# A change to a kernel

A Trainium2 kernel in raw Bass. Each change is traced through the code before it is run; then its result is given, and at the end why.

## The inputs

From the reference program:

~~~python
kernel_name = 'mk_macaron_d1_jaxref_r4_7463c1'
~~~

The reference program's inputs, by name, type and shape:

~~~text
L0_attn_x: float32 [4, 1024, 256]
L0_attn_Wq: float32 [256, 256]
L0_attn_bq: float32 [256]
L0_attn_Wk: float32 [256, 256]
L0_attn_bk: float32 [256]
L0_attn_Wv: float32 [256, 256]
L0_attn_bv: float32 [256]
L0_attn_Wo: float32 [256, 256]
L0_attn_bo: float32 [256]
L0_attn_J_attn: float32 [16, 16, 16]
L0_attn_lambda_attn: float32 []
L0_ffn_Wg: float32 [256, 8]
L0_ffn_W_in: float32 [8, 256, 1024]
L0_ffn_W_out: float32 [8, 512, 256]
~~~

## The kernel

This version passes the check below. Parts that the changes do not touch are left out, as marked.

~~~python
from contextlib import ExitStack
import concourse.bass as bass
from concourse import mybir
F32 = mybir.dt.float32
F32R = mybir.dt.float32r
BF16 = mybir.dt.bfloat16
I32 = mybir.dt.int32
ALU = mybir.AluOpType
ACT = mybir.ActivationFunctionType
AX = mybir.AxisListType
P = 128
BATCH, SEQ, D = 4, 1024, 256
TOK = BATCH * SEQ
NT = TOK // P
KD = D // P
EXP, TOPK, FF = 8, 2, 512
CAP = 1280
ST = CAP // P
# ... lines 19 to 21 left out
ROW = 264
LN_EPS = 1e-5
CHUNKS = [(0, 512), (512, 512), (1024, 256)]
class Kit:
# ... lines 26 to 33 left out
    def part(self, eng):
# ... lines 35 to 43 left out
    def sems_until(self, ctx, prefix, names):
        some = [ctx.enter_context(self.nc.semaphore(f"{prefix}_{n}")) for n in names.split()]
# ... lines 46 to 51 left out
    def sem(self, name):
        return self.ctx.enter_context(self.nc.semaphore(name))
# ... lines 54 to 67 left out
    link.done = 0
# ... lines 69 to 86 left out
        "stats": kit.sb("stats", [P, NT, 6]),
# ... lines 88 to 90 left out
HEADS, HD = 16, 16
GH = 4
NG = HEADS // GH
HP = 32
HV = HD + 1
PACK = 6 * HD
KT = SEQ // P
QC = 512
def tile_stats(nc, c, t):
    return nc.vector.bn_stats(c["stats"][:].rearrange("p t s -> p (t s)")[:, bass.ds(t * 6, 6)], c["x"][:, bass.ds(t * D, D)])
def load_x(kit, c, sp, x_dram):
    xv = x_dram.rearrange("(t p) d -> p t d", p=P)
    n = NT // 4
    for q in range(4):
        sp.dma_start(c["x"][:, q * n * D:(q + 1) * n * D].rearrange("p (t d) -> p t d", d=D),
                     xv[:, q * n:(q + 1) * n, :]).then_inc(c["x_in"][q], 16)
def clear_aside(c, sp, sum_dram):
    sp.wait_ge(c["blank_ready"], 1)
    for q in range(2):
        sp.dma_start(sum_dram[TOK + q * CAP // 2:TOK + (q + 1) * CAP // 2, :].rearrange("(p j) c -> p (j c)", p=P), c["blank"][:]).then_inc(c["zeroed"], 16)
def build_constants(kit, c, pool, link):
    nc = kit.nc
    nc.gpsimd.memset(c["blank"][:], 0.0).then_inc(c["blank_ready"], 1)
# ... lines 114 to 116 left out
    link(nc.gpsimd.affine_select(out=c["ident"][:], in_=c["ident"][:], compare_op=ALU.not_equal, fill=1.0,
                                 base=0, pattern=[[-1, P]], channel_multiplier=1))
    link(nc.gpsimd.affine_select(out=c["before_bf"][:], in_=c["before_bf"][:], compare_op=ALU.is_ge, fill=0.0,
                                 base=-1, pattern=[[1, P]], channel_multiplier=-1))
    link(nc.gpsimd.affine_select(out=c["mask"][:, QC - P:], in_=c["mask"][:, QC - P:], compare_op=ALU.is_ge,
                                 fill=MASKED, base=0, pattern=[[-1, P]], channel_multiplier=1))
    link(nc.gpsimd.iota(c["rank_i"][:], pattern=[[-1, EXP]], base=EXP, channel_multiplier=0))
    link(nc.gpsimd.tensor_copy(c["rank"][:], c["rank_i"][:]))
    link(nc.gpsimd.affine_select(out=c["before_tile"][:], in_=c["before_tile"][:], compare_op=ALU.is_ge, fill=0.0,
                                 base=-1, pattern=[[1, NK]], channel_multiplier=-1))
    link(nc.gpsimd.iota(c["spots_i"][:], pattern=[[1, P]], base=0, channel_multiplier=0))
    link(nc.gpsimd.tensor_copy(c["spots"][:], c["spots_i"][:]))
    link(nc.gpsimd.iota(c["lane_i"][:], pattern=[[0, 1]], base=0, channel_multiplier=1))
    link(nc.gpsimd.tensor_copy(c["lane"][:], c["lane_i"][:]))
# ... lines 131 to 137 stand in the diff
    link(nc.vector.tensor_scalar(mean, mean, 0.5, None, ALU.mult))
    link(nc.vector.tensor_tensor(a, me, mo, ALU.subtract))
    link(nc.vector.tensor_tensor(a, a, a, ALU.mult))
# ... lines 141 to 146 stand in the diff
    link(nc.vector.tensor_tensor(b, b, ve, ALU.mult))
    link(nc.vector.tensor_scalar(b, b, -0.5, 1.5, ALU.mult, ALU.add))
    link(nc.vector.tensor_tensor(rstd, a, b, ALU.mult))
NIN, NOUT = KD * 2 * FF, KF * D
W_PARTS = [(z * NIN // 2, (z + 1) * NIN // 2) for z in range(2)] + [(NIN, NIN + NOUT)]
def expert_weights(kit, ctx, r):
    sb = lambda n, dt=F32: kit.sb(f"e{r}_{n}", [P, NIN + NOUT], dt, ctx)
    whole = lambda n: kit.sb(f"e{r}_{n}", [P, SLOTS], I32, ctx)
    return {"raw": sb("w_raw"), "hi": [sb(f"w_hi{u}", F32R) for u in range(2)], "lo": [sb(f"w_lo{u}", F32R) for u in range(2)],
# ... lines 156 to 161 left out
def gather_slots(pool, held, xn_dram, e, j):
    at = e * ST + j
    pool.indirect_dma_start(held["slots"][e % 2][:, j * ROW:(j + 1) * ROW], None, xn_dram,
                            bass.IndirectOffsetOnAxis(ap=held["token"][:, at:at + 1], axis=0)).then_inc(held["slots_in"][e % 2][chunk_of(j)], 16)
# ... lines 166 to 171 left out
def route(kit, c, r, x_dram, wg_dram, w_in_dram, w_out_dram, xn_dram, sum_dram, held):
    nc, x, wg = kit.nc, c["x"], c["wg"]
    CH, G = 2, NT // 4
    U = NT // CH
    PIECES = 4
    N = NK // PIECES
    HALVES = [slice(0, U), slice(U, NT)] if r == 0 else [slice(0, NT)]
    with ExitStack() as ctx:
        sb = lambda n, s, dt=F32: kit.sb(f"r{r}_{n}", s, dt, ctx)
        ps = lambda n, s: kit.ps(f"r{r}_{n}", s, ctx)
        mean, rstd = sb("mean", [P, NT]), sb("rstd", [P, NT])
        tmp = [sb(f"tmp{i}", [P, NT]) for i in range(3)]
# ... lines 184 to 206 left out
        stats_done = kit.sem(f"r{r}_stats_done")
# ... lines 208 to 211 left out
        with nc.Block() as block:
# ... lines 213 to 239 left out
                for j in range(FIRST_TILES):
                    gather_slots(nc.gpsimd, held, xn_dram, 0, j)
            @block.vector
# ... lines 243 to 250 stand in the diff
                for part, tiles in enumerate(HALVES):
                    if r == 0:
                        for t in range(NT)[tiles]:
                            if t % (NT // 4) == 0:
                                dve.wait_ge(c["x_in"][t // (NT // 4)], 16)
                            tile_stats(nc, c, t).then_inc(stats_done, 1)
                        dve.wait_ge(stats_done, tiles.stop)
                    normalize(tiles, part)
                dve.wait_ge(c["made"], 1)
                def choose(i):
                    tiles = slice(i * U, (i + 1) * U)
# ... lines 262 to 278 left out
                    nc.vector.tensor_copy(hot_bf[:, :, tiles, :], hot[:, :, tiles, :]).then_inc(hot_ready, 1)
# ... lines 280 to 340 left out
            def _(act):
                if r == 0:
                    nc.scalar.dma_start(c["wg"][:], wg_dram.rearrange("(k p) e -> p k e", p=P)).then_inc(c["wg_in"], 16)
                def roots(part):
                    tiles = HALVES[part]
# ... lines 346 to 352 left out
                def taken(g):
                    act.wait_ge(lgT_done, g + 1)
                    if g >= 2:
                        act.wait_ge(logits_done, g - 1)
                    nc.scalar.copy(lgT[g % 2][:], lgT_ps[0:EXP, :]).then_inc(lgT_ready, 1)
# ... lines 358 to 448 left out
def experts(kit, c, r, w_in_dram, w_out_dram, xn_dram, sum_dram, held, out_dram):
    nc = kit.nc
    with ExitStack() as ctx:
        sb = lambda n, s, dt=F32: kit.sb(f"e{r}_{n}", s, dt, ctx)
        ps = lambda n, s: kit.ps(f"e{r}_{n}", s, ctx)
        w_raw, w_hi, w_lo = held["raw"], held["hi"], held["lo"]
# ... lines 455 to 466 left out
        o_ps = [ps(f"o{u}", [P, 512]) for u in range(2)]
# ... lines 468 to 485 left out
        with nc.Block() as block:
# ... lines 487 to 497 left out
            def _(pool):
                last_row = nc.gpsimd.to_reg(TOK + CAP - 1)
                def send(e, ci):
                    c0, n = CHUNKS[ci]
                    for j in range(c0 // P, (c0 + n) // P):
                        pool.wait_ge(res_ready, e * ST + j + 1 + RES0)
                        kit.part(pool)
                        at = e * ST + j
# ... lines 506 to 641 left out
            def _(pe):
                pe.sem_inc(s_lo_done, 1)
                pe.sem_inc(res_ready, RES0)
                def transposes(e, u, tile, ci):
# ... lines 646 to 648 left out
                    for j in range(n // P):
                        for k in range(KD):
                            at = (c0 // P + j) * ROW + k * P
# ... lines 652 to 706 left out
U_HALF = QC // P
FIRST_LATER = SEQ // QC
ALL_HALVES = BATCH * SEQ // QC
def projections(kit, ctx, w):
    sb = lambda n, s, dt=F32: kit.sb(f"q_{n}", s, dt, ctx)
    proj = {"w": w, "loads": 3 + 2 * KD + 2 + 1,
            "hi": sb("w_hi", [P, PROJ_W + KD * P], F32R), "lo": sb("w_lo", [P, PROJ_W + KD * P], F32R),
            "bias": sb("bias", [P, 3, KD]), "mean": sb("mean", [P, NT]), "rstd": sb("rstd", [P, NT]),
            "vals": sb("vals", [P, NG, U_HALF, GH, HV]),
            "tq_hi": sb("tq_hi", [P, QC], F32R), "tq_lo": sb("tq_lo", [P, QC], F32R),
            "bv": sb("bv", [P, D]), "lam": sb("lam", [P, 1])}
    proj["in"], proj["split"] = kit.sems("q", "w_in w_split")
    proj["x_in"] = kit.sems("q_x_in", "0 1 2 3")
    return proj
def wt(a, m, k, e0, n):
    return a[:, (m * KD + k) * D + e0:(m * KD + k) * D + e0 + n]
# ... lines 723 to 725 left out
HALF, OUTS = GH * HD, 2 * 16
# ... lines 727 to 739 left out
def load_projections(eng, proj):
    w, loaded = proj["w"], proj["in"]
# ... lines 742 to 751 left out
def load_group(eng, group, packs, v_dram, gi, sem):
    qp, kp, vg = group
    rows = packs.rearrange("n a (r j) c -> n (a r) (j c)", j=GH)[bass.ds(gi, 1), :, :]
    for t, to, at, n in ((qp, 0, 0, 4 * HD), (qp, 4 * HD, 0, 2 * HD), (kp, 0, 4 * HD, 2 * HD), (kp, 2 * HD, 4 * HD, 4 * HD)):
        eng.dma_start(t[to:to + n, :, :].rearrange("p j c -> p (j c)").bitcast(F32),
                      rows[:, at:at + n, :].rearrange("o p c -> (o p) c")).then_inc(sem, 16)
    eng.dma_start(vg[:].rearrange("p t h c -> p (t h c)"), v_dram[gi, :, :, :].rearrange("p t c -> p (t c)")).then_inc(sem, 16)
# ... lines 759 to 762 left out
def project(kit, c, passing, proj, sum_dram, packs, v_dram, group, group_in):
    nc, x = kit.nc, c["x"]
    U = QC // P
    with ExitStack() as ctx:
        sb = lambda n, s, dt=F32: kit.sb(f"q_{n}", s, dt, ctx)
        ps = lambda n, s: kit.ps(f"q_{n}", s, ctx)
        mean, rstd, vals, raw = proj["mean"], proj["rstd"], proj["vals"], proj["raw"]
        tmp = [sb(f"tmp{i}", [P, NT]) for i in range(3)]
        w_hi, w_lo, bias, bv, lam = (proj[n] for n in ("hi", "lo", "bias", "bv", "lam"))
        stage = [sb(f"stage{u}", [P, D]) for u in range(U)]
        x_hi, x_lo = ([sb(f"{n}{u}", [P, KD, QC], F32R) for u in range(2)] for n in ("x_hi", "x_lo"))
        full = {n: [sb(f"{n}{u}", [P, QC]) for u in range(KD)] for n in ("q", "tq", "t", "k", "tk")}
        tq_hi, tq_lo = ([proj[n], sb(f"{n}1", [P, QC], F32R)] for n in ("tq_hi", "tq_lo"))
# ... lines 776 to 779 left out
        v_ps = [ps(f"v{u}", [P, QC]) for u in range(2)]
        (stats_done, v_ready, root_ready, root_done, normed, tposed, x_hi_done, x_lo_done,
         y_done, full_done, hi_done, lo_done, tq_rest, t_done, t_read, v_done, v_read, v_out, pool_lo) = kit.sems_until(
# ... lines 783 to 788 stand in the diff
            @block.sync
            def _(sp):
                rows = lambda a: a.rearrange("p (t d) -> p t d", d=D)
                def reload(b):
                    sp.dma_start(rows(x[:])[:, b * BT:(b + 1) * BT, :],
                                 sum_dram[b * SEQ:(b + 1) * SEQ, :].rearrange("(t p) d -> p t d", p=P)).then_inc(proj["x_in"][b], 16)
                reload(0)
                load_projections(sp, proj)
                for b in range(1, BATCH):
                    reload(b)
                for sem, n in ((pool_lo, 6), (tq_rest, 2), (lo_done, 2), (t_read, 2), (full_done, 8), (v_out, 16)) + tuple((out, OUTS) for out in q_out + k_out):
                    sp.sem_inc(sem, n)
                for i in HALVES:
                    for g in range(KD):
                        sp.wait_ge(pool_lo, 6 + (i + 1) * 6 - (3 if g == 0 else 0))
                        send_pack(sp, packs, pack[g], i, g, slice(K_HI, 8), k_out[g])
                        sp.wait_ge(lo_done, 2 + (i + 1) * 2 - (1 if g == 0 else 0))
# ... lines 806 to 815 stand in the diff
                pool.wait_ge(v_ready, 1)
                nc.gpsimd.memset(vals[:, :, :, :, HD:HD + 1], 1.0).then_inc(v_ready, 1)
                pool.wait_ge(v_ready, 2)
                nc.gpsimd.memset(group[1][PACK:PACK + 1, :, :].bitcast(F32), 1.0).then_inc(v_ready, 1)
# ... lines 820 to 823 left out
                            pool.wait_ge(hi_done, i * 10 + g * 5 + (1, 3, 4)[n])
                            nc.gpsimd.tensor_tensor(pack[g][:, lo, :], full[name][g][:], pack[g][:, hi, :].bitcast(F32),
                                                    ALU.subtract).then_inc(pool_lo, 1)
# ... lines 827 to 840 stand in the diff
                    for u in range(U):
                        t = i * U + u
                        nc.vector.tensor_scalar(stage[u][:], x[:, bass.ds(t * D, D)],
                                                mean[:, bass.ds(t, 1)], rstd[:, bass.ds(t, 1)],
                                                ALU.subtract, ALU.mult).then_inc(normed, 1)
                def x_rest(i, half):
                    dve.wait_ge(x_hi_done, i + 1)
                    nc.vector.tensor_tensor(x_lo[half][:], tp[:], x_hi[half][:].bitcast(F32), ALU.subtract).then_inc(x_lo_done, 1)
                def splits(i, g):
                    for n, (name, to) in enumerate((("q", pack[g][:, Q_HI, :]), ("tq", tq_hi[g][:]),
                                                    ("k", pack[g][:, K_HI, :]), ("tk", pack[g][:, TK_HI, :]))):
                        dve.wait_ge(full_done, 8 + i * 8 + g * 4 + n + 1)
                        if name in "qk":
                            kit.part(dve)
                            dve.wait_ge((q_out if name == "q" else k_out)[g], OUTS + i * OUTS)
# ... lines 856 to 869 left out
                def body():
                    for half in range(2):
                        i = half
# ... lines 873 to 890 stand in the diff
                nc.vector.tensor_scalar(proj["bias"][:, 2, :], proj["bias"][:, 0, :], 0.25, None, ALU.mult).then_inc(proj["split"], 1)
# ... lines 892 to 898 stand in the diff
                    act.wait_ge(root_ready, done)
                    ts = slice(b0 * BT, b1 * BT)
                    nc.scalar.activation(rstd[:, ts], tmp[2][:, ts], ACT.Sqrt).then_inc(root_done, 1)
                def x_high(i, half):
                    act.wait_ge(tposed, i + 2)
                    nc.scalar.copy(x_hi[half][:], tp[:]).then_inc(x_hi_done, 1)
                def body():
                    for half in range(2):
                        i = half
                        for g in range(KD):
                            if g == 1 and i + 1 < FIRST_LATER:
                                x_high(i + 1, 1 - half)
                            for m in range(2):
                                n = g * 2 + m
                                names = (("q", "tq"), ("k", "tk"))[m]
                                act.wait_ge(y_done, i * 4 + n + 1)
# ... lines 915 to 925 left out
                act.wait_ge(proj["in"], proj["loads"] * 16)
# ... lines 927 to 931 left out
            def _(pe):
# ... lines 933 to 935 left out
                def split_product(out, terms, last_sem):
                    for z, (a, b) in enumerate(terms):
                        last = nc.tensor.matmul(out, a, b, start=(z == 0), stop=(z == len(terms) - 1))
                    last.then_inc(last_sem, 1)
# ... lines 940 to 959 left out
                def values(i, half, u):
                    pe.wait_ge(v_read, i * U + u + 1)
                    split_product(v_ps[u % 2][:, 0:D], [(a[half][:, k, u * P:(u + 1) * P], wt(b, 2, k, 0, D)) for k in range(KD)
                                                        for a, b in ((x_hi, w_hi), (x_lo, w_hi), (x_hi, w_lo))], v_done)
                def body():
                    for half in range(2):
                        i = half
                        go_on = i + 1 < FIRST_LATER
# ... lines 968 to 985 left out
def attend(kit, c, proj, sum_dram, packs, v_dram, o_dram, inv_dram, bo_dram, group, group_in):
    nc, x = kit.nc, c["x"]
    GROUPS = BATCH * NG
    NB = 3
# ... lines 990 to 996 left out
    NS = len(STEPS)
    UNITS = [(0, 0), (3, 0), (1, 0), (4, 0), (2, 0), (5, 0), (4, 1), (6, 0), (5, 1), (7, 0), (6, 1), (7, 1)]
    NU = len(UNITS)
    with ExitStack() as ctx:
        sb = lambda n, s, dt=F32: kit.sb(f"a_{n}", s, dt, ctx)
        ps = lambda n, s: kit.ps(f"a_{n}", s, ctx)
        tiles = [group] + [group_tiles(kit, ctx, u) for u in range(1, NB)]
# ... lines 1004 to 1007 left out
        neg = [c["stats"][:].rearrange("p t s -> p (t s)")[0:KT, 0:P].bitcast(F32R), sb("neg1", [KT, P], F32R)[:]]
        o_sb = [sb(f"o_sb{u}", [P, QC]) for u in range(2)]
        w_hi, w_lo, bias, bv, lam, vals, tq_hi, tq_lo = (proj[n] for n in ("hi", "lo", "bias", "bv", "lam", "vals", "tq_hi", "tq_lo"))
        x_hi, x_lo = (sb(n, [P, KD, QC], F32R) for n in ("x_hi", "x_lo"))
# ... lines 1012 to 1017 left out
        NM = 3
        m_ps = [ps(f"m{u}", [P, QC]) for u in range(NM)]
        o_ps = ps("o", [P, QC])
# ... lines 1021 to 1023 left out
        (normed, tposed, x_hi_done, x_rest, y_done, full_done, xh_in, high, low, t_done, t_full, v_done, v_read, v_out, q_out, k_out, blank) = kit.sems(
            "b", "normed tposed x_hi_done x_rest y_done full_done xh_in high low t_done t_full v_done v_read v_out q_out k_out blank")
        x_back = kit.sems("b_x_back", "0 1 2 3")
        loaded = [group_in] + kit.sems("a_loaded", "1 2")
# ... lines 1028 to 1033 left out
        SHARE = [2] * (NS * GH)
        Q, PER_GROUP, LEAD, LAG = NS * GH, GH * NU, NU, 4
        assert len(SHARE) == Q and sum(SHARE) == PER_GROUP
        EVENTS, after_units = [], [0]
        for k in range(GROUPS * PER_GROUP + LAG):
            if k < GROUPS * PER_GROUP:
# ... lines 1040 to 1042 left out
            after_units.append(len(EVENTS))
        def events(g, q):
            first = PER_GROUP * (g + 1) + LEAD + sum(SHARE[:q])
            at = lambda units: after_units[min(units, len(after_units) - 1)]
# ... lines 1047 to 1056 stand in the diff
            what = IN_GROUP[g % 2].get(q) if 0 <= g < HOSTS else None
            return [what[:1] + (half_in(g),) + what[1:]] if what else []
        def first_events():
            some = []
            for at, event in enumerate(EVENTS[:after_units[PER_GROUP + LEAD]]):
                some += [what[:1] + (FIRST_LATER,) + what[1:] for what in IN_FIRST.get(at, ())]
                some.append(event)
            return some
        ORDER = first_events()
        for g in range(GROUPS):
            for q in range(Q):
                ORDER += events(g, q) + project_at(g, q)
        def kind(event):
            return event[0] if type(event[0]) is str else "turn" if event[2] is None else "max"
        BANK, BEFORE, used = {}, {}, [(-NM, None)] * NM
        for at, event in enumerate(ORDER):
            u = min(range(NM), key=lambda z: used[z][0])
            BANK[event], BEFORE[event] = u, used[u][1]
            used[u] = (at + (4 if kind(event) in "xytv" else 0), event)
        def bank(event):
            return BANK[event]
        def nth(i, g=0):
            return (i - FIRST_LATER) * KD + g
        def groups(body):
            for g in range(GROUPS):
                body(g, g % NB)
        with nc.Block() as block:
            @block.sync
            def _(sp):
# ... lines 1086 to 1093 stand in the diff
                    sp.wait_ge(low, nth(i, g) * 5 + 4)
                    send_pack(sp, packs, pack, i, g, slice(K_HI, 8), k_out)
# ... lines 1096 to 1102 stand in the diff
                    load_half(sp, xh, sum_dram, i, xh_in)
                def all_out(i):
# ... lines 1105 to 1122 stand in the diff
                for q in range(4):
                    rows = slice(q * TOK // 4, (q + 1) * TOK // 4)
                    sp.dma_start(x[:, q * NT // 4 * D:(q + 1) * NT // 4 * D].rearrange("p (t d) -> p t d", d=D),
                                 sum_dram[rows, :].rearrange("(t p) d -> p t d", p=P)).then_inc(x_back[q], 16)
                for g in range(HOSTS, GROUPS - NB):
                    next_groups(g, g % NB)
                for ch in range(2):
                    sp.wait_ge(stored[ch], OUT0 + (GROUPS - NG) * 16)
                sp.dma_start(sums, of_heads(o_dram)[0:EARLY // 2, HD, :, :]).then_inc(sums_in, 16)
# ... lines 1132 to 1134 left out
                for ch in range(2):
                    sp.wait_ge(stored[ch], OUT0 + GROUPS * 16)
            @block.gpsimd
            def _(pool):
# ... lines 1139 to 1141 left out
                pool.sem_inc(made, 1)
                def split(i, g, some):
                    for z, (order, whole, hi, lo) in enumerate(some):
                        nc.gpsimd.tensor_copy(hi, whole).then_inc(high, 1)
                    for z, (order, whole, hi, lo) in enumerate(some):
                        pool.wait_ge(high, nth(i, g) * 5 + order + 1)
                        nc.gpsimd.tensor_tensor(lo, whole, hi.bitcast(F32), ALU.subtract).then_inc(low, 1)
                def queries(i, g):
                    if nth(i, g):
                        pool.wait_ge(q_out, nth(i, g) * OUTS)
                    pool.wait_ge(full_done, nth(i, g) * 4 + 2)
                    split(i, g, ((0, full[1], tq_hi[:], tq_lo[:]), (1, full[0], pack[:, Q_HI, :], pack[:, Q_LO, :])))
                def keys(i, g):
                    if nth(i, g):
                        pool.wait_ge(k_out, nth(i, g) * OUTS)
                    pool.wait_ge(full_done, nth(i, g) * 4 + 4)
                    split(i, g, ((2, full[2], pack[:, K_HI, :], pack[:, K_LO, :]), (3, full[3], pack[:, TK_HI, :], pack[:, TK_LO, :])))
                def tangents(i, g):
                    pool.wait_ge(t_full, nth(i, g) + 1)
                    split(i, g, ((4, full[1], pack[:, T_HI, :], pack[:, T_LO, :]),))
                def rest_of_half(i, g):
                    queries(i, g)
                    keys(i, g)
                    tangents(i, g)
                BO_FROM, BO_TILES = HOSTS + 1, NT // (GROUPS - HOSTS - 2) // 2
                xv = x[:].rearrange("p (t d) -> p t d", d=D)
                def add_bo(g, n):
                    t0 = ((g - BO_FROM) * 2 + n) * BO_TILES
                    if g == BO_FROM and n == 0:
                        pool.wait_ge(bo_in, 16)
                    pool.wait_ge(x_back[t0 // (NT // 4)], 16)
# ... lines 1173 to 1183 stand in the diff
                            if z == 0:
                                pool.wait_ge(weighed, 2 + g * NS * GH + (s + 1) * GH)
                                kit.part(pool)
                            block_w = wts[(u * NS + s) % 2][:, :, col:col + P]
                            nc.gpsimd.affine_select(out=block_w, in_=block_w, compare_op=ALU.is_ge, fill=0.0, base=0,
                                                    pattern=[[0, GH], [1, P]], channel_multiplier=-1).then_inc(cleared, 1)
                        if s == 1:
                            if g < HOSTS:
                                rest_of_half(half_in(g), g % 2)
                            elif BO_FROM <= g < GROUPS - 1:
                                for n in range(2):
                                    add_bo(g, n)
                groups(body)
# ... lines 1197 to 1203 stand in the diff
                        dve.wait_ge(xh_in, (i - FIRST_LATER) * 16)
                    for u in range(U_HALF):
                        t = i * U_HALF + u
# ... lines 1207 to 1228 stand in the diff
                    dve.wait_ge(maxed, m + 1)
                    width = (qt + 1) * P - part * QC if part or qt < 4 else QC
                    top, products = parts[h % 2][:, qt, part:part + 1], m_ps[at][:, 0:width]
                    if (qt + 1) * P == part * QC + width:
                        kit.part(dve)
                        nc.vector.tensor_tensor_reduce(products, products, c["mask"][:, QC - width:], 1.0, MASKED,
                                                       ALU.add, ALU.max, top).then_inc(max_read, 1)
                    else:
                        nc.vector.reduce_max(top, products, AX.X).then_inc(max_read, 1)
                    if z == NU - 1:
                        dve.wait_ge(max_read, m + 1)
# ... lines 1240 to 1255 stand in the diff
            def _(act):
                act.sem_inc(mixed, 2)
                def negate(n, h):
                    act.wait_ge(turned, n * GH + h + 1 + 2)
                    if h >= 2:
                        act.wait_ge(row_in[h - 2], (n + 1) * 16)
                    elif n:
                        act.wait_ge(row_in[h + 2], n * 16)
                    nc.scalar.activation(neg[h % 2], m_ps[bank((n, h, None))][0:KT, 0:P], ACT.Copy, scale=-1.0).then_inc(negated, 1)
                def row(n, h):
                    act.wait_ge(negated, n * GH + h + 1)
                    nc.scalar.dma_start(qp[n % NB][PACK:PACK + 1, h, :].bitcast(F32), neg[h % 2].bitcast(F32)).then_inc(row_in[h], 16)
                def take(g, ch):
                    act.wait_ge(mixed, 2 + g * NS + (2, 6)[ch])
                    act.wait_ge(stored[ch], OUT0 + g * 16)
                    nc.scalar.copy(o_sb[ch][:], o_ps[:]).then_inc(o_taken, 1)
# ... lines 1272 to 1275 left out
                def queries_or_keys(i, g, m, at):
                    act.wait_ge(y_done, nth(i, g) * 2 + m + 1)
                    if m == 0:
                        if nth(i, g):
                            act.wait_ge(low, nth(i, g) * 5)
                        nc.scalar.activation(full[0], m_ps[at][:], ACT.Identity, bias=bias[:, 2, g:g + 1], scale=0.25).then_inc(full_done, 1)
                    else:
                        nc.scalar.activation(full[2], m_ps[at][:], ACT.Identity, bias=bias[:, 1, g:g + 1]).then_inc(full_done, 1)
                    nc.scalar.activation(full[2 * m + 1], m_ps[at][:], ACT.Tanh, bias=bias[:, m, g:g + 1]).then_inc(full_done, 1)
                def tangents(i, g, at):
# ... lines 1286 to 1294 stand in the diff
                def body(g, u):
                    for s in range(NS):
                        for j in range(GH):
                            q = s * GH + j
                            act.wait_ge(scored, g * NS * GH + q + 1)
# ... lines 1300 to 1307 left out
                            for n, h, z in (events(g, q - 1) if q else events(g - 1, Q - 1) if g else []):
# ... lines 1309 to 1324 left out
            def _(pe):
                pe.sem_inc(weighed, 2)
                pe.sem_inc(o_taken, 1)
                def free_bank(event):
                    last = BEFORE[event]
                    if last is None:
                        return
                    what = kind(last)
                    if what == "turn":
                        pe.wait_ge(negated, last[0] * GH + last[1] + 1)
                    elif what == "max":
                        pe.wait_ge(max_read, last[0] * PER_GROUP + last[1] * NU + last[2] + 1)
                    elif what == "x":
                        pe.wait_ge(x_rest, nth(*last[1:]) + 1)
                    elif what == "y":
                        pe.wait_ge(full_done, nth(*last[1:3]) * 4 + last[3] * 2 + 2)
# ... lines 1341 to 1347 stand in the diff
                    return last
                def turn_x(i, k, at):
                    pe.wait_ge(normed, (i - FIRST_LATER + 1) * U_HALF)
                    for u in range(U_HALF):
                        last = nc.tensor.transpose(m_ps[at][:, u * P:(u + 1) * P], xh[:, u * D + k * P:u * D + (k + 1) * P], c["ident"][:])
                    last.then_inc(tposed, 1)
                def queries_or_keys(i, g, m, at):
                    if (g, m) == (0, 0):
                        pe.wait_ge(x_rest, nth(i + 1))
                    split_product(m_ps[at][:], [(wt(a, m, k, g * P, P), b[:, k, :]) for k in range(KD)
                                                for a, b in ((w_hi, x_hi), (w_hi, x_lo), (w_lo, x_hi))]).then_inc(y_done, 1)
# ... lines 1359 to 1371 stand in the diff
                def max_unit(n, h, z):
                    qt, part = UNITS[z]
                    if (h, z) == (0, 0):
                        pe.wait_ge(loaded[n % NB], (n // NB + 1) * NL * 16)
                    free_bank((n, h, z))
                    width = (qt + 1) * P - part * QC if part or qt < 4 else QC
                    stream = max(width, 2 * P)
                    nc.tensor.matmul(m_ps[bank((n, h, z))][:, 0:stream], qp[n % NB][0:PACK, h, qt * P:(qt + 1) * P],
                                     kp[n % NB][0:PACK, h, part * QC:part * QC + stream], start=True, stop=True).then_inc(maxed, 1)
                def turn(n, h):
                    pe.wait_ge(topped, n * GH + h + 1)
                    free_bank((n, h, None))
                    nc.tensor.transpose(m_ps[bank((n, h, None))][0:KT, 0:P], tops[h % 2][:], c["ident"][:]).then_inc(turned, 1)
# ... lines 1385 to 1392 left out
                def score(g, u, s, j):
# ... lines 1394 to 1397 left out
                    pe.wait_ge(weighed, g * NS * GH + q + 1)
                    for kt, col, q0, w, lead in blocks:
                        at = ch * QC + q0
# ... lines 1401 to 1403 left out
                def mix(g, u, s, blocks, done):
                    ch = STEPS[s][0]
                    for kt, col, q0, w, lead in blocks:
# ... lines 1407 to 1410 left out
                        for j in range(GH):
                            pe.wait_ge(weighed, 2 + g * NS * GH + s * GH + j + 1)
                            last = nc.tensor.matmul(o_ps[j * HP:j * HP + HV, q0:q0 + w], vg[u][:, kt, j, :],
                                                    wts[(u * NS + s) % 2][:, j, col:col + w], start=(kt == 0),
                                                    stop=(kt == ch * 4 + 2), skip_group_check=True)
# ... lines 1416 to 1421 stand in the diff
                            to_come = events(g, q)
                            ahead(to_come[:1])
                            score(g, u, s, j)
                            ahead(to_come[1:2])
                            if s:
                                blocks = STEPS[s - 1][1]
                                when = {1: (3,), 2: (1, 3), 3: (2, 3)}[len(blocks)]
                                part = {j_: blocks[n:n + 1] if n + 1 < len(when) else blocks[n:] for n, j_ in enumerate(when)}.get(j)
                                if part:
                                    mix(g, u, s - 1, part, j == 3)
                            ahead(to_come[2:])
# ... lines 1433 to 1439 stand in the diff
    nc, x = kit.nc, c["x"]
    U = QC // P
    with ExitStack() as ctx:
        wo = kit.sb("p_wo", [P, KD, D], F32, ctx)
        sums = kit.sb("p_sums", [P, QC], F32, ctx)
        o, inv, mean = ([kit.sb(f"p_{n}{u}", [P, KD, QC], F32, ctx) for u in range(2)] for n in ("o", "inv", "mean"))
        NY = U
        y_ps = [kit.ps(f"p_y{u}", [P, QC], ctx) for u in range(NY)]
        wo_in, sums_in, inverted, inv_out, averaged, y_done, y_read, stats_done = kit.sems(
            "p", "wo_in sums_in inverted inv_out averaged y_done y_read stats_done")
        o_in = kit.sems("p_o_in", "0 1")
        NL = KD * 2
        assert BATCH * HEADS * SEQ == P * QC
        with nc.Block() as block:
            @block.sync
            def _(sp):
                sp.dma_start(sums[EARLY:, :], of_heads(o_dram)[EARLY // 2:, HD, :, :]).then_inc(sums_in, 16)
# ... lines 1457 to 1460 left out
                def load(b, half):
                    sp.wait_ge(averaged, b * 2 + half + 1)
                    for k in range(KD):
                        heads = bass.ds(b * HEADS + k * HK, HK)
                        sp.dma_start(o[half][:, k, :], of_heads(o_dram)[heads, 0:HD, half, :]).then_inc(o_in[half], 16)
                        sp.dma_start(inv[half][:, k, :], inv_of[heads, half:half + 1, :]
                                     .to_broadcast([HK, HD, QC])).then_inc(o_in[half], 16)
# ... lines 1468 to 1477 left out
            def _(dve):
                dve.wait_ge(sums_in, 16)
                nc.vector.reciprocal(sums[EARLY:, :], sums[EARLY:, :]).then_inc(inverted, 1)
                with nc.vector.Fori(0, BATCH) as b:
                    def add(half):
# ... lines 1483 to 1518 left out
def program(nc, x, w, out):
    with ExitStack() as ctx:
        kit = Kit(nc, ctx)
        c = constants(kit)
        scratch = lambda name, shape: nc.dram_tensor(name, shape, F32, kind="Internal").ap()
        xn_dram = scratch("normalized", (TOK, ROW))
        sum_dram = scratch("sums", (TOK + CAP, D))
        packs = scratch("packs", (BATCH * NG, 8, GH * HD, SEQ))
        v_dram = scratch("values", (BATCH * NG, P, KT, GH * HV))
# ... lines 1528 to 1535 left out
            c["blank"] = kit.sb("blank", [P, ST // 2 * D], F32, first)
            for name, width in (("rank_i", EXP), ("spots_i", P), ("lane_i", 1), ("aside_i", SLOTS)):
                c[name] = kit.sb(name, [P, width], I32, first)
            c["x_in"] = kit.sems("const_x_in", "0 1 2 3")
            c["wg_in"], c["made"], c["blank_ready"], c["zeroed"] = kit.sems("const", "wg_in made blank_ready zeroed")
            mixture(0, None)
        with ExitStack() as passing:
            with ExitStack() as attention:
                group = group_tiles(kit, attention, 0)
                group_in = kit.sem("a_loaded_0")
                proj = projections(kit, attention, w)
# ... lines 1547 to 1578 left out
~~~

## The check

Each version is built for the chip and then run in the instruction-level simulator with its race detector on. The run must end, and the outputs must be finite and agree with the reference within bounds. A version can fail by a data race, a semaphore race, a deadlock, NaN or inf, wrong values, a read of memory that it has not written, or a refusal by the build. The simulator fills memory that was never written with NaN and refuses most reads of bytes that still belong to an earlier tile.

## Change 1, to the kernel above

~~~diff
--- before.py
+++ after.py
@@ -131,7 +131,7 @@
     link(nc.gpsimd.iota(c["aside_i"][:].rearrange("p (e j) -> p e j", e=EXP), pattern=[[0, EXP], [P, ST]], base=TOK + P, channel_multiplier=1))
     link(nc.gpsimd.tensor_copy(c["aside"][:], c["aside_i"][:]))
     pool.sem_inc(c["made"], 1)
-def rstd_of(nc, link, mean, rstd, stats, tmp, root_ready, act_ready, done=1):
+def variance_of(nc, link, mean, stats, tmp, root_ready):
     me, qe, mo, qo = stats[:, :, 1], stats[:, :, 2], stats[:, :, 4], stats[:, :, 5]
     a, b, ve = tmp
     link(nc.vector.tensor_tensor(mean, me, mo, ALU.add))
@@ -141,6 +141,8 @@
     link(nc.vector.tensor_tensor(b, qe, qo, ALU.add))
     link(nc.vector.tensor_scalar(b, b, 1.0 / D, LN_EPS, ALU.mult, ALU.add))
     nc.vector.scalar_tensor_tensor(ve, a, 0.25, b, ALU.mult, ALU.add).then_inc(root_ready, 1)
+def rstd_of(nc, link, rstd, tmp, act_ready, done=1):
+    a, b, ve = tmp
     nc.vector.wait_ge(act_ready, done)
     link(nc.vector.reciprocal(a, rstd))
     link(nc.vector.tensor_tensor(b, a, a, ALU.mult))
@@ -243,8 +245,9 @@
             def _(dve):
                 link = chain(kit, dve, "dve_step")
                 def normalize(tiles, part):
-                    rstd_of(nc, link, mean[:, tiles], rstd[:, tiles], c["stats"][:, tiles, :], [a[:, tiles] for a in tmp],
-                            root_ready, root_done, part + 1)
+                    some = [a[:, tiles] for a in tmp]
+                    variance_of(nc, link, mean[:, tiles], c["stats"][:, tiles, :], some, root_ready)
+                    rstd_of(nc, link, rstd[:, tiles], some, root_done, part + 1)
                     for t in range(NT)[tiles]:
                         nc.vector.tensor_scalar(xn[:, t * D:(t + 1) * D], x[:, t * D:(t + 1) * D], mean[:, t:t + 1],
                                                 rstd[:, t:t + 1], ALU.subtract, ALU.mult).then_inc(normed, 1)
@@ -783,6 +786,7 @@
             passing, "q", "stats_done v_ready root_ready root_done normed tposed x_hi_done x_lo_done "
             "y_done full_done hi_done lo_done tq_rest t_done t_read v_done v_read v_out pool_lo")
         q_out, k_out = kit.sems_until(passing, "q_q_out", "0 1"), kit.sems_until(passing, "q_k_out", "0 1")
+        proj["outs"] = [(out, OUTS + FIRST_LATER * OUTS) for out in q_out + k_out] + [(v_out, 16 + FIRST_LATER * NG * 16)]
         BT = NT // BATCH
         HALVES = range(FIRST_LATER)
         with nc.Block() as block:
@@ -806,10 +810,6 @@
                         send_pack(sp, packs, pack[g], i, g, slice(0, K_HI), q_out[g])
                     sp.wait_ge(v_read, (i + 1) * U + 2)
                     send_values(sp, v_dram, vals, i, v_out)
-                for out in q_out + k_out:
-                    sp.wait_ge(out, OUTS + FIRST_LATER * OUTS)
-                sp.wait_ge(v_out, 16 + FIRST_LATER * NG * 16)
-                load_group(nc.sync, group, packs, v_dram, 0, group_in)
             @block.gpsimd
             def _(pool):
                 nc.gpsimd.memset(vals[:], 0.0).then_inc(v_ready, 1)
@@ -827,14 +827,18 @@
             @block.vector
             def _(dve):
                 link = chain(kit, dve, "dve_step")
-                def statistics(b0, b1, done):
-                    for b in range(b0, b1):
-                        dve.wait_ge(proj["x_in"][b], 16)
-                        for t in range(b * BT, (b + 1) * BT):
-                            tile_stats(nc, c, t).then_inc(stats_done, 1)
+                tiles_of = lambda b0, b1: slice(b0 * BT, b1 * BT)
+                def statistics(b):
+                    dve.wait_ge(proj["x_in"][b], 16)
+                    for t in range(b * BT, (b + 1) * BT):
+                        tile_stats(nc, c, t).then_inc(stats_done, 1)
+                def variances(b0, b1):
+                    ts = tiles_of(b0, b1)
                     dve.wait_ge(stats_done, b1 * BT)
-                    ts = slice(b0 * BT, b1 * BT)
-                    rstd_of(nc, link, mean[:, ts], rstd[:, ts], c["stats"][:, ts, :], [a[:, ts] for a in tmp], root_ready, root_done, done)
+                    variance_of(nc, link, mean[:, ts], c["stats"][:, ts, :], [a[:, ts] for a in tmp], root_ready)
+                def deviations(b0, b1, done):
+                    ts = tiles_of(b0, b1)
+                    rstd_of(nc, link, rstd[:, ts], [a[:, ts] for a in tmp], root_done, done)
                 dve.sem_inc(tposed, 1)
                 def norm(i):
                     dve.wait_ge(tposed, i + 1)
@@ -873,18 +877,27 @@
                         go_on = i + 1 < FIRST_LATER
                         if go_on:
                             norm(i + 1)
+                            statistics(1)
                         splits(i, 0)
                         tangents(i, 0)
+                        if not go_on:
+                            variances(1, BATCH)
                         if go_on:
                             x_rest(i + 1, 1 - half)
                         splits(i, 1)
                         tangents(i, 1)
+                        if go_on:
+                            statistics(2)
                         dve.wait_ge(v_out, 16 + i * NG * 16)
                         for u in range(U):
                             dve.wait_ge(v_done, i * U + u + 1)
                             nc.vector.tensor_tensor(vals[:, :, u, :, 0:HD], v_ps[u % 2][:, 0:D].rearrange("p (g h c) -> p g h c", h=GH, c=HD),
                                                     bv[:].rearrange("p (g h c) -> p g h c", h=GH, c=HD), ALU.add).then_inc(v_read, 1)
-                statistics(0, 1, 1)
+                        if go_on:
+                            statistics(3)
+                statistics(0)
+                variances(0, 1)
+                deviations(0, 1, 1)
                 norm(0)
                 dve.wait_ge(proj["split"], 1)
                 nc.vector.tensor_tensor(proj["lo"][:], raw[:], proj["hi"][:].bitcast(F32), ALU.subtract).then_inc(proj["split"], 1)
@@ -892,7 +905,7 @@
                 x_rest(0, 0)
                 dve.wait_ge(v_ready, 2)
                 body()
-                statistics(1, BATCH, 2)
+                deviations(1, BATCH, 2)
             @block.scalar
             def _(act):
                 def roots(b0, b1, done):
@@ -1047,10 +1060,10 @@
             return EVENTS[at(first):at(first + SHARE[q])]
         LATER = range(FIRST_LATER, ALL_HALVES)
         HOSTS = 2 * (len(LATER) - 1)
-        IN_FIRST = {0: (("x", 0), ("x", 1), ("y", 0, 0), ("y", 0, 1), ("v", 0), ("v", 1)), 8: (("t", 0),),
-                    20: (("y", 1, 0), ("y", 1, 1)), 34: (("t", 1),)}
-        IN_GROUP = ({0: ("x", 0), 1: ("x", 1), 4: ("y", 0, 0), 6: ("y", 0, 1), 13: ("t", 0), 20: ("v", 0), 22: ("v", 1)},
-                    {4: ("y", 1, 0), 6: ("y", 1, 1), 13: ("t", 1)})
+        IN_FIRST = {0: (("x", 0), ("x", 1), ("y", 0, 0), ("y", 0, 1), ("v", 0), ("v", 1), ("v", 2), ("v", 3), ("t", 0)),
+                    8: (("y", 1, 0),), 12: (("y", 1, 1),), 40: (("t", 1),)}
+        IN_GROUP = ({0: ("x", 0), 3: ("x", 1), 5: ("y", 0, 0), 6: ("y", 0, 1), 13: ("t", 0), 18: ("v", 0), 21: ("v", 1), 23: ("v", 2)},
+                    {5: ("y", 1, 0), 6: ("y", 1, 1), 9: ("v", 3), 15: ("t", 1)})
         def half_in(g):
             return FIRST_LATER + 1 + g // 2
         def project_at(g, q):
@@ -1086,8 +1099,6 @@
                 def next_groups(g, u):
                     sp.wait_ge(mixed, MIX0 + (g + 1) * NS)
                     load_group(nc.sync, tiles[u], packs, v_dram, g + NB, loaded[u])
-                for g in range(1, NB):
-                    load_group(nc.sync, tiles[g], packs, v_dram, g, loaded[g])
                 for ch in range(2):
                     sp.sem_inc(stored[ch], OUT0)
                 def packs_out(i, g):
@@ -1096,7 +1107,7 @@
                     sp.wait_ge(low, nth(i, g) * 5 + 5)
                     send_pack(sp, packs, pack, i, g, slice(0, K_HI), q_out)
                 def values_out(i):
-                    sp.wait_ge(v_read, nth(i + 1))
+                    sp.wait_ge(v_read, (i + 1 - FIRST_LATER) * U_HALF)
                     send_values(sp, v_dram, vals, i, v_out)
                 def next_half(i):
                     sp.wait_ge(tposed, nth(i))
@@ -1105,18 +1116,24 @@
                     sp.wait_ge(q_out, nth(i + 1) * OUTS)
                     sp.wait_ge(k_out, nth(i + 1) * OUTS)
                     sp.wait_ge(v_out, (i + 1 - FIRST_LATER) * NG * 16)
+                for out, n in proj["outs"]:
+                    sp.wait_ge(out, n)
+                load_group(nc.sync, tiles[0], packs, v_dram, 0, loaded[0])
                 next_half(FIRST_LATER + 1)
+                packs_out(FIRST_LATER, 0)
+                load_group(nc.sync, tiles[1], packs, v_dram, 1, loaded[1])
                 values_out(FIRST_LATER)
-                packs_out(FIRST_LATER, 0)
+                load_group(nc.sync, tiles[2], packs, v_dram, 2, loaded[2])
                 packs_out(FIRST_LATER, 1)
                 for g in range(HOSTS):
                     i = half_in(g)
-                    packs_out(i, g % 2)
                     if g % 2 == 0:
+                        packs_out(i, 0)
                         if i + 1 in LATER:
                             next_half(i + 1)
+                    else:
                         values_out(i)
-                    else:
+                        packs_out(i, 1)
                         all_out(i)
                     next_groups(g, g % NB)
                 sp.dma_start(bo[:], bo_dram.partition_broadcast(P)).then_inc(bo_in, 16)
@@ -1173,11 +1190,11 @@
                     nc.gpsimd.tensor_tensor(xv[:, t0:t0 + BO_TILES, :], xv[:, t0:t0 + BO_TILES, :],
                                             bo[:].unsqueeze(1).to_broadcast([P, BO_TILES, D]), ALU.add).then_inc(bo_added, 1)
                 rest_of_half(FIRST_LATER, 0)
-                pool.wait_ge(low, nth(FIRST_LATER, 1) * 5)
+                rest_of_half(FIRST_LATER, 1)
+                pool.wait_ge(low, nth(FIRST_LATER + 1) * 5)
                 for u in range(1, NB):
                     link(nc.gpsimd.memset(kp[u][PACK:PACK + 1, :, :].bitcast(F32), 1.0))
                 pool.sem_inc(made, 1)
-                rest_of_half(FIRST_LATER, 1)
                 def body(g, u):
                     for s in range(NS):
                         for z, (kt, col, q0, w, lead) in enumerate(on_diagonal(s)):
@@ -1197,7 +1214,6 @@
             @block.vector
             def _(dve):
                 dve.wait_ge(made, 1)
-                nc.vector.memset(o_ps[:], 0.0).then_inc(blank, 1)
                 dve.sem_inc(turned, 2)
                 def norm(i):
                     if nth(i):
@@ -1207,22 +1223,15 @@
                         here = xh[:, u * D:(u + 1) * D]
                         nc.vector.tensor_scalar(here, here if nth(i) else x[:, t * D:(t + 1) * D], proj["mean"][:, t:t + 1],
                                                 proj["rstd"][:, t:t + 1], ALU.subtract, ALU.mult).then_inc(normed, 1)
-                def taken(i, k, at):
-                    if nth(i):
-                        dve.wait_ge(y_done, nth(i) * 2)
-                        dve.wait_ge(v_done, nth(i))
-                    dve.wait_ge(tposed, nth(i, k) + 1)
-                    nc.vector.tensor_copy(x_hi[:, k, :], m_ps[at][:]).then_inc(x_hi_done, 1)
+                def rest_of_x(i, k, at):
                     dve.wait_ge(x_hi_done, nth(i, k) + 1)
                     nc.vector.tensor_tensor(x_lo[:, k, :], m_ps[at][:], x_hi[:, k, :].bitcast(F32), ALU.subtract).then_inc(x_rest, 1)
-                def add_bias(i, w, at):
+                def add_bias(i, u, at):
                     if nth(i):
                         dve.wait_ge(v_out, (i - FIRST_LATER) * NG * 16)
-                    dve.wait_ge(v_done, nth(i, w) + 1)
-                    for v in range(2):
-                        last = nc.vector.tensor_tensor(vals[:, :, 2 * w + v, :, 0:HD], m_ps[at][:, v * D:(v + 1) * D].rearrange("p (g h c) -> p g h c", h=GH, c=HD),
-                                                       bv[:].rearrange("p (g h c) -> p g h c", h=GH, c=HD), ALU.add)
-                    last.then_inc(v_read, 1)
+                    dve.wait_ge(v_done, (i - FIRST_LATER) * U_HALF + u + 1)
+                    nc.vector.tensor_tensor(vals[:, :, u, :, 0:HD], m_ps[at][:, 0:D].rearrange("p (g h c) -> p g h c", h=GH, c=HD),
+                                            bv[:].rearrange("p (g h c) -> p g h c", h=GH, c=HD), ALU.add).then_inc(v_read, 1)
                 def seen(n, h, z, at):
                     qt, part = UNITS[z]
                     m = n * PER_GROUP + h * NU + z
@@ -1240,16 +1249,28 @@
                         dve.wait_ge(turned, n * GH + h + 1)
                         nc.vector.reduce_max(tops[h % 2][:], parts[h % 2][:], AX.X).then_inc(topped, 1)
                         dve.wait_ge(topped, n * GH + h + 1)
+                def step(some):
+                    for event in some:
+                        if kind(event) == "max":
+                            seen(*event, bank(event))
+                        elif kind(event) == "v":
+                            add_bias(*event[1:], bank(event))
+                        elif kind(event) == "t" and event[2] == KD - 1 and event[1] + 1 in LATER:
+                            norm(event[1] + 1)
+                def late(some):
+                    for event in some:
+                        if kind(event) == "x":
+                            rest_of_x(*event[1:], bank(event))
                 norm(FIRST_LATER)
-                for event in ORDER:
-                    if kind(event) == "max":
-                        seen(*event, bank(event))
-                    elif kind(event) == "x":
-                        taken(*event[1:], bank(event))
-                    elif kind(event) == "v":
-                        add_bias(*event[1:], bank(event))
-                    elif kind(event) == "t" and event[2] == KD - 1 and event[1] + 1 in LATER:
-                        norm(event[1] + 1)
+                nc.vector.memset(o_ps[:], 0.0).then_inc(blank, 1)
+                for event in first_events():
+                    step([event])
+                    late([event])
+                for g in range(GROUPS):
+                    for q in range(Q):
+                        step(events(g, q) + project_at(g, q))
+                        if q:
+                            late(project_at(g, q - 1))
                 dve.wait_ge(sums_in, 16)
                 nc.vector.reciprocal(sums, sums).then_inc(inverted, 1)
             @block.scalar
@@ -1286,9 +1307,17 @@
                     act.wait_ge(t_done, nth(i, g) + 1)
                     act.wait_ge(low, nth(i, g) * 5 + 2)
                     nc.scalar.activation(full[1], m_ps[at][:], ACT.Copy, scale=lam[:, 0:1]).then_inc(t_full, 1)
+                def high_of_x(i, k, at):
+                    if nth(i):
+                        act.wait_ge(y_done, nth(i) * 2)
+                        act.wait_ge(v_done, (i - FIRST_LATER) * U_HALF)
+                    act.wait_ge(tposed, nth(i, k) + 1)
+                    nc.scalar.copy(x_hi[:, k, :], m_ps[at][:]).then_inc(x_hi_done, 1)
                 def projected(some):
                     for event in some:
-                        if kind(event) == "y":
+                        if kind(event) == "x":
+                            high_of_x(*event[1:], bank(event))
+                        elif kind(event) == "y":
                             queries_or_keys(*event[1:], bank(event))
                         elif kind(event) == "t":
                             tangents(*event[1:], bank(event))
@@ -1341,7 +1370,7 @@
                     elif what == "t":
                         pe.wait_ge(t_full, nth(*last[1:]) + 1)
                     else:
-                        pe.wait_ge(v_read, nth(*last[1:]) + 1)
+                        pe.wait_ge(v_read, (last[1] - FIRST_LATER) * U_HALF + last[2] + 1)
                 def split_product(out, terms):
                     for z, (a, b) in enumerate(terms):
                         last = nc.tensor.matmul(out, a, b, start=(z == 0), stop=(z == len(terms) - 1))
@@ -1359,13 +1388,9 @@
                 def tangents(i, g, at):
                     pe.wait_ge(low, nth(i, g) * 5 + 1)
                     split_product(m_ps[at][:], [(jt(w_hi, g), tq_hi[:]), (jt(w_hi, g), tq_lo[:]), (jt(w_lo, g), tq_hi[:])]).then_inc(t_done, 1)
-                def values(i, w, at):
-                    for v in range(2):
-                        u = 2 * w + v
-                        last = split_product(m_ps[at][:, v * D:(v + 1) * D],
-                                             [(a[:, k, u * P:(u + 1) * P], wt(b, 2, k, 0, D)) for k in range(KD)
-                                              for a, b in ((x_hi, w_hi), (x_lo, w_hi), (x_hi, w_lo))])
-                    last.then_inc(v_done, 1)
+                def values(i, u, at):
+                    split_product(m_ps[at][:, 0:D], [(a[:, k, u * P:(u + 1) * P], wt(b, 2, k, 0, D)) for k in range(KD)
+                                                     for a, b in ((x_hi, w_hi), (x_lo, w_hi), (x_hi, w_lo))]).then_inc(v_done, 1)
                 def projected(event):
                     free_bank(event)
                     {"x": turn_x, "y": queries_or_keys, "t": tangents, "v": values}[event[0]](*event[1:], bank(event))
@@ -1416,6 +1441,8 @@
                     if done:
                         last.then_inc(mixed, 1)
                 def body(g, u):
+                    if g == 1:
+                        pe.wait_ge(made, 2)
                     for s in range(NS):
                         for j in range(GH):
                             q = s * GH + j
@@ -1433,7 +1460,6 @@
                             ahead(project_at(g, q))
                     mix(g, u, NS - 1, STEPS[NS - 1][1], True)
                 ahead(first_events())
-                pe.wait_ge(made, 2)
                 pe.wait_ge(blank, 1)
                 groups(body)
 def project_out(kit, c, o_dram, inv_dram, wo_dram):
~~~

### Trace

1. Hunks in order.
 - `rstd_of` splits into `variance_of` and `rstd_of`; `route` calls both.
 - `project` stores `proj["outs"]` (`q_out`, `k_out`, `v_out` targets). Its sync block loses three kinds of wait and the load of group 0.
 - DVE statistics for batches 1 to 3 move into `body`, touching `c["stats"]`, `mean`, `tmp`, `stats_done`, `root_ready`.
 - `IN_FIRST` and `IN_GROUP` change; "v" becomes four events per half.
 - The attend sync queue is reordered, with the `outs` waits placed there.
 - Pool: `rest_of_half(FIRST_LATER, 1)` goes before the `kp` memsets.
 - DVE: the `o_ps` memset moves, `taken` becomes `rest_of_x`, and `add_bias` works per 128-row tile.
 - ACT gains `high_of_x`. PE: `free_bank`, `values` and the place of `made` change.

2. Split of the deviation. `variance_of` ends with `ve` incrementing `root_ready`; `rstd_of` waits `act_ready` before `reciprocal(a, rstd)`. In `route` the sequence is the old one. In `project`, `deviations(0, 1, 1)` follows `variances(0, 1)`; the second variance runs at i=1 and its deviation after `body()`. Does anything overwrite `tmp[...][8:32]` between? No `norm`, `splits` or `x_rest` names `tmp`. Overwriting `a` is behind `root_done` ≥ 2, which follows the completed `ve`.

3. Statistics counts. BT=8. `statistics(0)` brings 8; i=0 adds `statistics(1)`, `(2)`, `(3)` for 32; `variances(1, 4)` at i=1 waits 32. Each waits `proj["x_in"][b]`, and sync issues all reloads before its pack waits, so DVE does not block the load. Columns read by `norm(1)` are tiles 4 to 7, while the variance writes 8 to 31. Clean.

4. "v" counts. `values(i, u)` increments `v_done` once, four per half. `add_bias` waits (i−2)·4+u+1: 1 first, 4 for u=3, 24 at i=7. `free_bank` waits the same number on `v_read`; `values_out` waits (i+1−2)·4. `high_of_x` at i=3 waits `y_done` 4 and `v_done` 4, so `x_hi` is not overwritten under matmuls of half 2. Each split product fills columns 0 to 255 of its own bank. Consistent.

5. Order of x. ACT copies `m_ps` to `x_hi`, then DVE waits `x_hi_done` and subtracts, so the two engines do not meet in the bank; PE reuses it after `x_rest`. DVE does the subtraction one step late. Can PE need that bank in the next step? PER_GROUP=48 with shares of 2 gives Q=24. In the loop over groups, an x event at position p is marked p+4, so events p+1 to p+4 pick the other banks even with a turn among them. DVE reaches `late` by then. The last x index is 3, so the missing `late` at q=0 loses nothing.

6. Attend sync queue. `loaded[0]` comes after the `outs` waits; `next_half(3)` waits `tposed` 2; `packs_out(2, 0)` waits `low` 4 and 5. Pool's `rest_of_half(2, 1)` waits `q_out` 32, delivered by that send. "t",1 sits at event 40, before group 1's first unit near 48. Group 1's load follows `packs_out(2, 0)` and does not need `low` 10. `next_groups(1)` loads group 4 after `all_out(3)`. No cycle appears.

7. `made` now precedes only group 1. Max units read `[0:PACK]`, not row 96, so ahead work does not need the ones. Row 96 of `group` is set in `project`. The wait at g=1 guards the scores of groups 1 and 2. `blank` still guards `o_ps`. Closed.

8. What went with the removed sync waits? Formerly `project` did not end until `q_out` and `k_out` reached OUTS·3=96 and `v_out` reached 16+2·64=144. The last sends of half 1, `send_values(sp, v_dram, vals, 1, v_out)` and the packs, can now be in flight when the block ends. The engines' meeting there is no completion of a DMA: the Trainium skill, in "DMA: Bandwidth & Descriptors", gives the completion semaphore as the ordering available.

9. Who writes those source bytes next? `vals` lives in `proj` and attend takes the same buffer: `vals, tq_hi, tq_lo = (proj[n] ...)`. First writer: `add_bias(2, 0, at)`. Its guard is `if nth(i): dve.wait_ge(v_out, ...)`; nth(2)=0, so no wait. Even with one, that `v_out` is attend's own "b" semaphore, not the "q" one of the project block.

10. Could another chain order it? DVE follows `v_done` 1, from PE's `values(2, 0)`. That follows y, which follows `x_rest`, `x_hi_done`, `tposed`, `normed`, and `norm(2)` reading `x`. `norm(2)` has `nth`=0, so no `xh_in` wait. `free_bank` for v depends on x, y or v events. In `IN_FIRST` every v comes at index 0, ahead of the first max unit, so `loaded[0]`, the only thing behind the `outs` waits, is not in the chain. DVE's `made` 1 comes from pool, whose lines 1139 to 1141 are left out. Project's DVE waited `v_out` only for 16+1·64=80 in its last half, which covers half 0 and leaves half 1's four DMAs uncovered.

11. Possibly the same hole for `pack[g]` of `project`: its allocation is in left-out lines. If it belongs to the project stack, attend's tiles may take its bytes while `send_pack` still reads. `tq` buffers are not DMA sources.

12. Weighing. Counts, banks and queue order hold. The fault is the read of `vals` by half 1's outgoing DMAs against the DVE write in `add_bias(2, ·)`, with only sync waiting for `outs`. In time the DMA probably ends earlier, so values would likely be right, yet no printed line orders the pair. The forecast is a data race, with some doubt for the unseen pool lines and block end.

Verdict before the run: it fails with a data race (chance of passing: 27 in 100).

### Result

The version failed with a data race.

~~~text
RaceCondition: Single-core race (core 0)
WRITE(q_vals) without proper synchronization with prior op READ(q_vals) that updates q_v_out to 96, but this WRITE only waited on q_v_out >= 80. The prior op is SDMA packets on HWDGE queue of SP (qSPDynamicHW) engines 0,1,2,3,4,5,6,7,8,9,10,11,12,13,14,15 (#66 on engine 0).
Prior Instruction I-4841 :  SP DMACopy wait:S[q_v_read]>=10 out=[dt.float32@values_set+272:[[544, 128], [1, 272]]] in=[dt.float32@q_vals_set:[[1088, 128], [1, 272]]] queue=qSPDynamicHW mode=Copy oob_is_err=True cce_op=AluOpType.bypass single_packet=False ant_dge_precooked=True  update:S[q_v_out]+=16
Current Instruction I-6100 : DVE TensorTensor wait:S[b_v_done]>=1 out=[dt.float32@q_vals_set:[[1088, 128], [272, 4], [17, 4], [1, 16]]] in=[dt.float32@a_m1_psum_set:[[512, 128], [1, 256]], dt.float32@q_bv_set:[[256, 128], [1, 256]]] op=AluOpType.add  update:S[b_v_read]++1
~~~

## Trying a fix

Steps 8 to 10 found it: `add_bias(2, 0, at)` (I-6100) writes `q_vals` after DVE waited `q_v_out` only to 80, while `send_values` (I-4841) still reads. DVE needs 144 there. Step 11's `pack` likely has the same hole, so ACT waits too, before the `full` writes that release Pool.

~~~diff
--- before.py
+++ after.py
@@ -1230,4 +1230,6 @@
                     if nth(i):
                         dve.wait_ge(v_out, (i - FIRST_LATER) * NG * 16)
+                    elif u == 0:
+                        dve.wait_ge(*proj["outs"][-1])
                     dve.wait_ge(v_done, (i - FIRST_LATER) * U_HALF + u + 1)
                     nc.vector.tensor_tensor(vals[:, :, u, :, 0:HD], m_ps[at][:, 0:D].rearrange("p (g h c) -> p g h c", h=GH, c=HD),
@@ -1300,4 +1302,7 @@
                         if nth(i, g):
                             act.wait_ge(low, nth(i, g) * 5)
+                        else:
+                            for out, n in proj["outs"][:-1]:
+                                act.wait_ge(out, n)
                         nc.scalar.activation(full[0], m_ps[at][:], ACT.Identity, bias=bias[:, 2, g:g + 1], scale=0.25).then_inc(full_done, 1)
                     else:
~~~

DVE now waits for 16 + 2·64 = 144 before its first write of `vals`, and ACT waits for 96 on each pack semaphore; Pool's splits follow through `full_done`. All those DMAs are issued before `attend` starts, so no cycle can form. The earlier writes of `x_hi` and `x_lo` raised no message. What remains is an overlay of freed bytes in left-out allocations, or a later fault in the reordered banks that this race hid. Chance of passing: 77 in 100.

The patched version passed the check.

The run confirms that DVE's wait for 144 ends the reported race; the patched version was not run on a chip. That hunk cures the fault. ACT's waits rest on a guess at the left-out allocation of `pack`, and no run tested them alone. They add order that no message asked for, and give up the overlap of half 1's pack sends with attend's first `full` writes. The moved loads and the split statistics stay.

## Why change 1 failed

The old kernel closed `project` with `sp.wait_ge(v_out, 16 + FIRST_LATER * NG * 16)` before its block ended. That wait protected the first `add_bias`, which had no wait of its own at `nth(i)`=0. The deciding rule is in the Trainium skill's "DMA: Bandwidth & Descriptors": only the full completion count shows that a DMA is done. A chip is exposed too, since a late DMA could send half 2's values as half 1's (not run).

The trace in hindsight. The forecast before the change's run was right, and steps 8 to 10 decided it. Step 10 is false in one clause: "`loaded[0]`, the only thing behind the `outs` waits". `next_half(FIRST_LATER + 1)`, every `packs_out`, `values_out` and the other group loads also stand behind them on the SP queue; none precedes the first `add_bias`, so the finding stands. Step 10 also left open pool's hidden lines before `made`; the message settles that they give no cover. Step 11 rests on the left-out allocation of `pack[g]`. The failing run stopped at `vals`, and the patched version has ACT waits there, so neither run shows whether that hole was real. Step 12's "In time the DMA probably ends earlier" is a guess (not run).

To carry over. When end-of-block waits on outgoing DMAs move to a later block's queue, take the bytes of each source buffer, whether the buffer outlives the block or is freed and its bytes are taken by a later tile. Check that an engine that writes those bytes next is ordered after the completion of every DMA that reads them, for instance by a wait of its own, or through a chain, for the full count. A guard that skips the first iteration, or counts another block's semaphore of the same Python name, does not do that.
